# A change to a kernel

A Trainium2 kernel in Tile for eight cores. Each change is traced through the code before it is run; then its result is given, and at the end why.

## The reference

~~~python
import numpy as np
import jax
import jax.numpy as jnp
def _softmax(x, axis=-1):
    return jax.nn.softmax(x, axis=axis)
def _gelu(x):
    return jax.nn.gelu(x, approximate=True)
def _silu(x):
    return jax.nn.silu(x)
def _sigmoid(x):
    return jax.nn.sigmoid(x)
def _layernorm(x, axis=-1, eps=1e-05):
    m = jnp.mean(x, axis=axis, keepdims=True)
    v = jnp.var(x, axis=axis, keepdims=True)
    return (x - m) / jnp.sqrt(v + eps)
def _scatter_add(tgt, idx, src, axis=0):
    return tgt.at[idx].add(src)
def _segment_sum(src, seg, n):
    return jax.ops.segment_sum(src, seg, n)
kernel_name = 'mk_adj_resnorm_d2_adj_r2_4374d4'
def setup_float32(seed: int=0):
    np.random.seed(seed)
    _w = jnp.asarray
    def _rec_inputs():
        import jax
        import jax.numpy as jnp
        _gk = jax.random.key(0)
        x = 7.22e-05 + 1 * jax.random.normal(jax.random.fold_in(_gk, 1), (1354, 512), jnp.float32)
        _a = jax.random.bernoulli(jax.random.fold_in(_gk, 2), 0.0118168, (1354, 1354))
        _a = jnp.logical_or(_a, jnp.eye(1354, dtype=bool))
        _af = _a.astype(jnp.float32)
        _af = _af * jax.random.uniform(jax.random.fold_in(_gk, 3), (1354, 1354), jnp.float32, 0.05, 1)
        adj = _af
        return (x, adj)
    x, adj = _rec_inputs()
    def _L0_gnn_setup():
        import jax, jax.numpy as jnp
        import numpy as np
        N = 4096
        IN_FEATURES = 512
        OUT_FEATURES = 512
        key = jax.random.key(0)
        k_x, k_adj, k_w, k_b = jax.random.split(key, 4)
        x = jax.random.normal(k_x, (N, IN_FEATURES), dtype=jnp.float32)
        adj = jax.random.uniform(k_adj, (N, N), dtype=jnp.float32)
        stdv = 1.0 / np.sqrt(OUT_FEATURES)
        weight = jax.random.uniform(k_w, (IN_FEATURES, OUT_FEATURES), dtype=jnp.float32, minval=-stdv, maxval=stdv)
        bias = jax.random.uniform(k_b, (OUT_FEATURES,), dtype=jnp.float32, minval=-stdv, maxval=stdv)
        return {'x': x, 'adj': adj, 'weight': weight, 'bias': bias}
    _L0_gnn_all = _L0_gnn_setup()
    _L0_gnn_in = {k: v for k, v in _L0_gnn_all.items() if k in ('weight', 'bias')}
    del _L0_gnn_all
    def _L1_gnn_setup():
        import jax, jax.numpy as jnp
        import numpy as np
        N = 4096
        D = 512
        def adjacent_mat(adj):
            adj = adj + jnp.eye(adj.shape[0], dtype=adj.dtype)
            deg = jnp.sum(adj, axis=1)
            dinv = jnp.where(deg > 0, deg ** (-0.5), 0.0).astype(adj.dtype)
            return dinv[:, None] * adj * dinv[None, :]
        key = jax.random.key(0)
        k1, k2 = jax.random.split(key)
        x = jax.random.normal(k1, (N, D), dtype=jnp.float32)
        Coefficient2 = 1e-08 * jnp.ones((N, N), dtype=jnp.float32)
        A = jax.random.uniform(k2, (N, N), dtype=jnp.float32)
        return {'x': x, 'Coefficient2': Coefficient2, 'A': A}
    _L1_gnn_all = _L1_gnn_setup()
    _L1_gnn_in = {k: v for k, v in _L1_gnn_all.items() if k in ()}
    del _L1_gnn_all
    return {'x': x, 'adj': adj, 'L0_gnn_weight': _L0_gnn_in['weight'], 'L0_gnn_bias': _L0_gnn_in['bias']}
def reference_float32(x, adj, L0_gnn_weight, L0_gnn_bias):
    import jax
    import jax.numpy as jnp
    def _L0_gnn_ref(x, adj, weight, bias):
        import jax, jax.numpy as jnp
        import numpy as np
        N = 4096
        IN_FEATURES = 512
        OUT_FEATURES = 512
        support = jnp.matmul(x, weight)
        output = jnp.matmul(adj, support)
        return output + bias
    def _L1_gnn_ref(x, Coefficient2, A):
        import jax, jax.numpy as jnp
        import numpy as np
        N = 4096
        D = 512
        def adjacent_mat(adj):
            adj = adj + jnp.eye(adj.shape[0], dtype=adj.dtype)
            deg = jnp.sum(adj, axis=1)
            dinv = jnp.where(deg > 0, deg ** (-0.5), 0.0).astype(adj.dtype)
            return dinv[:, None] * adj * dinv[None, :]
        A_c = jax.lax.stop_gradient(A)
        adj = adjacent_mat((A_c + A_c.T) * 0.5)
        y = Coefficient2 @ adj
        y = y @ x
        return y
    x = _layernorm(x + _L0_gnn_ref(x, adj, L0_gnn_weight, L0_gnn_bias), axis=-1)
    x = _layernorm(x + _L1_gnn_ref(x, adj, adj), axis=-1)
    return x
_drawn_inputs = setup_float32
def setup_float32(seed=0):
    import zlib
    import numpy as np
    out = dict(_drawn_inputs(seed))
    spreads = {}
    factors = {}
    for name, (base, spread) in spreads.items():
        noise = np.random.default_rng([zlib.crc32(name.encode()), seed]).standard_normal(out[name].shape)
        drawn = base * np.exp(spread * noise) if base else spread * noise
        out[name] = jnp.asarray(drawn.astype(out[name].dtype))
    for name, factor in factors.items():
        out[name] = (out[name] * factor).astype(out[name].dtype)
    return out
def setup_inputs():
    return {k: jnp.asarray(v).astype(jnp.bfloat16) for k, v in setup_float32(0).items()}
def reference(**inputs):
    out = reference_float32(**{k: v.astype(jnp.float32) for k, v in inputs.items()})
    return jax.tree.map(lambda v: v.astype(jnp.bfloat16), out)
~~~

## The kernel

This version passes the check below.

~~~python
from concourse import mybir
import concourse.bass as bass
from concourse.masks import make_identity
from concourse.libnrt import PhysicalAddress, get_dma_mask_from_physical, logical_to_physical_core_id
ACT = mybir.ActivationFunctionType
ALU = mybir.AluOpType
AX = mybir.AxisListType
N = 1354
D = 512
H = 256
L = 171
ST = 169
MT = [(0, 128), (128, 43)]
KN = [128] * 10 + [88]
CH = [slice(0, H), slice(H, D)]
QW = 128
CQ = [slice(QW * c, QW * c + QW) for c in range(4)]
def input_shard_spec():
    return {}
def kernel(tc, ins, outs):
    nc = tc.nc
    bf = mybir.dt.bfloat16
    f32 = mybir.dt.float32
    A, x, W, b = ins["adj"], ins["x"], ins["L0_gnn_weight"], ins["L0_gnn_bias"]
    out = outs[0]
    G = [list(range(8))]
    def dram(h, off, dims):
        return bass.AP(tensor=h[:, :].tensor, offset=off, ap=[list(d) for d in dims])
    def sub(t, off, dims):
        a = t[:]
        return bass.AP(tensor=a.tensor, offset=a.offset + off, ap=[list(a.ap[0])] + [list(d) for d in dims])
    with (
        tc.sbuf_pool(name="sb", bufs=1) as sb,
        tc.psum_pool(name="ps", bufs=1) as ps,
    ):
        def pt_bank():
            return ps.tile([128, 512], f32, name="pt", bufs=2)
        def pu_bank():
            return ps.tile([128, 512], f32, name="pu", bufs=6)
        def pair(nm, dt, w=D):
            return [sb.tile([m, w], dt, name=f"{nm}{i}") for i, (_, m) in enumerate(MT)]
        arow = [sb.tile([128, N], bf, name=f"arow{i}") for i in range(2)]
        xrow1 = sb.tile([128, D], bf, name="xrow1")
        xm = sb.tile([128, 8, D], bf, name="xm")
        xt = sb.tile([128, 2, D], bf, name="xt")
        xz = sb.tile([128, D], bf, name="xz")
        acol = sb.tile([128, 10, L], bf, name="acol")
        acolz = sb.tile([88, L], bf, name="acolz")
        ws = [sb.tile([128, 2, D], bf, name=f"ws{j}") for j in range(2)]
        e0 = sb.tile([128, 128], bf, name="e0")
        pad = sb.tile([88, 7], f32, name="pad")
        mkz = sb.tile([88, 1], f32, name="mkz")
        mask = mkz[:]
        cm = sb.tile([128, 8], f32, name="cm")
        ones = sb.tile([128, 128], bf, name="ones")
        epst = sb.tile([128, 1], f32, name="epst")
        warm = sb.tile([128, 1], f32, name="warm")
        ident = sb.tile([128, 128], bf, name="ident")
        idt = sb.tile([128, 129], bf, name="idt")
        id1 = sb.tile([128, 44], bf, name="id1")
        idb = sb.tile([128, 43], bf, name="idb")
        arp = [sb.tile([128, 3, 128], bf, name=f"arp{i}") for i in range(2)]
        art = sb.tile([128, 10, L], bf, name="art")
        artz = sb.tile([88, L], bf, name="artz")
        asum = sb.tile([128, 10, L], bf, name="asum")
        asumz = sb.tile([88, L], bf, name="asumz")
        ut = sb.tile([128, 4, L], bf, name="ut")
        one_f = sb.tile([128, 1], f32, name="one_f")
        csum = sb.tile([128, 11, 2], f32, name="csum")
        junk = sb.tile([43, N], bf, name="junk")
        rsum = sb.tile([128, 2], f32, name="rsum")
        cpx = sb.tile([128, 8, 2], f32, name="cpx")
        cpy = sb.tile([43, 8, 2], f32, name="cpy")
        dd = sb.tile([128, 2], f32, name="dd")
        dg = sb.tile([128, 2], f32, name="dg")
        dinv = sb.tile([128, 2], f32, name="dinv")
        pen = sb.tile([128, 2], f32, name="pen")
        dhalf = sb.tile([128, 2], f32, name="dhalf")
        x1 = [sb.tile([128, D], bf, name=f"x1{i}") for i in range(2)]
        zr = pair("zr", bf)
        zd = pair("zd", f32)
        tr = pair("tr", bf)
        orow = pair("or", bf)
        Z, T = [[[sb.tile([128, 8, QW], bf, name=f"{nm}m{c}") for c in range(4)],
                 [sb.tile([128, 2, H], bf, name=f"{nm}t{h}") for h in range(2)],
                 [sb.tile([88, H], bf, name=f"{nm}z{h}") for h in range(2)]] for nm in "zt"]
        o0 = [sb.tile([128, 8, H], bf, name=f"o0{k}") for k in range(2)]
        o1 = sb.tile([43, 8, D], bf, name="o1")
        shared = [t[:] for fam in (Z, T) for ts in fam for t in ts] + [o0[0][:], o0[1][:], o1[:], cpx[:], cpy[:]]
        with (
            tc.collective(replica_groups=G, shared_outs=shared, sems=18) as cc,
            tc.manual_schedule(),
        ):
            xv = x[:1352, :].rearrange("(r l) f -> l r f", r=8)
            nc.scalar.dma_start(out=xm[:, 0:2, :], in_=xv[0:128, 0:2, :])
            pid = nc.sync.partition_id()
            pid_pe = nc.tensor.partition_id()
            pid_act = nc.scalar.partition_id()
            nc.vector.memset(ones[:], 1.0)
            nc.vector.memset(arow[1][:], 0.0)
            nc.vector.memset(epst[:], 1e-5)
            nc.vector.memset(xrow1[:], 0.0)
            nc.vector.memset(xz[64:], 0.0)
            nc.sync.dma_start(out=arow[0][:, 0:680], in_=A[bass.ds(pid * ST, 128), 0:680])
            nc.scalar.dma_start(out=arow[1][:43], in_=A[bass.ds(pid_act * ST + 128, 43), :])
            nc.sync.dma_start(out=arow[0][:, 680:N], in_=A[bass.ds(pid * ST, 128), 680:N])
            nc.sync.dma_start(out=xm[:, 2:5, :], in_=xv[0:128, 2:5, :])
            nc.sync.dma_start(out=xm[:, 5:8, :], in_=xv[0:128, 5:8, :])
            nc.sync.dma_start(out=xt[:].rearrange("p k f -> p (k f)"), in_=dram(x, 128 * D, [[ST * D, 8], [2 * D, 16], [1, 2 * D]]))
            nc.sync.dma_start(out=xz[:88], in_=dram(x, 160 * D, [[ST * D, 8], [D, 11], [1, D]]))
            nc.sync.dma_start(out=xz[96:97], in_=b[:].unsqueeze(0))
            for j in range(2):
                nc.sync.dma_start(out=ws[j][:], in_=W[256 * j:256 * j + 256, :].rearrange("(k p) f -> p k f", p=128))
            nc.sync.dma_start(out=xrow1[:43], in_=x[bass.ds(pid * ST + 128, 43), :])
            nc.vector.memset(one_f[:], 1.0)
            nc.vector.memset(e0[:], 0.0)
            nc.vector.memset(e0[96:97], 1.0)
            nc.vector.memset(rsum[:], 0.0)
            nc.vector.memset(dd[:], 0.0)
            nc.scalar.activation(warm[:], epst[:], ACT.Sqrt)
            make_identity(nc, ident[:])
            nc.gpsimd.memset(pad[:], 1.0)
            nc.gpsimd.affine_select(out=pad[:], in_=pad[:], compare_op=ALU.is_ge, fill=0.0, base=-9, pattern=[[-11, 7]], channel_multiplier=1)
            nc.gpsimd.affine_select(out=pad[:], in_=pad[:], compare_op=ALU.is_ge, fill=0.0, base=10, pattern=[[11, 7]], channel_multiplier=-1)
            nc.vector.tensor_reduce(mkz[:], pad[:], axis=AX.X, op=ALU.add)
            nc.vector.memset(cm[:], 0.0)
            nc.vector.memset(cm[:41], 1.0)
            nc.vector.memset(cm[:43, 7:8], 1.0)
            nc.vector.tensor_scalar(mkz[:], mkz[:], -1.0, 1.0, op0=ALU.mult, op1=ALU.add)
            nc.vector.tensor_copy(idt[:, 0:1], ones[:, 0:1])
            nc.vector.tensor_copy(idt[:, 1:129], ident[:])
            nc.vector.tensor_copy(id1[:, 0:43], ident[:, 0:43])
            nc.vector.tensor_copy(idb[:], ident[:, 0:43])
            nc.gpsimd.memset(x1[1][:], 0.0)
            def AT(q):
                return art[:, q, :] if q < 10 else artz[:]
            def AS(q):
                return asum[:, q, :] if q < 10 else asumz[:]
            def kt(fam, c, q):
                if q < 8:
                    return fam[0][c][:, q, :]
                w = slice(c % 2 * QW, c % 2 * QW + QW)
                return fam[1][c // 2][:, q - 8, w] if q < 10 else fam[2][c // 2][:, w]
            class Stage:
                def __init__(self, mat, fam, nm, own, bank):
                    self.mat, self.fam, self.bank, self.own = mat, fam, bank, own
                    self.sa = [sb.tile([128, 2, 128], bf, name=f"sa{nm}{h}") for h in range(2)]
                    for t in self.sa:
                        nc.gpsimd.memset(t[:], 0.0)
                    self.pms, self.pas = {}, {}
                def out(self, c):
                    return self.pms[c][:, 0:QW]
                def main(self, c, qs):
                    if c not in self.pms:
                        self.pms[c] = pu_bank()
                    for q in qs:
                        nc.tensor.matmul(self.out(c), lhsT=self.mat(q)[:, 0:128], rhs=kt(self.fam, c, q), start=(q == 0), stop=(q == 10))
                def own_main(self, c):
                    nc.tensor.matmul(self.out(c), lhsT=ident[:], rhs=self.own[0][:, CQ[c]], start=False, stop=False)
                def tail(self, c, qs=range(11)):
                    h, g = divmod(c, 2)
                    if h not in self.pas:
                        self.pas[h] = self.bank()
                    p = self.pas[h][:, 64 * g:64 * g + 43]
                    for q in qs:
                        nc.tensor.matmul(p, lhsT=kt(self.fam, c, q), rhs=self.mat(q)[:, 128:L], start=(g == 0 and q == 0), stop=(q == 10), skip_group_check=True)
                def tail_out(self, h, copy):
                    copy(self.sa[h][:, :, 0:43], self.pas[h][:, 0:128].rearrange("p (g c) -> p g c", g=2)[:, :, 0:43])
                def back(self, h):
                    p = pu_bank()[:, 0:H]
                    for g in range(2):
                        if self.own is not None:
                            nc.tensor.matmul(p[:, CQ[g]], lhsT=ident[:], rhs=self.own[1][:, CQ[2 * h + g]], start=True, stop=False)
                        nc.tensor.matmul(p[:, CQ[g]], lhsT=self.sa[h][:, g, :], rhs=ident[:], start=(self.own is None), stop=True)
                    return p[:43]
            K8, KR = list(range(8)), [8, 9, 10]
            s2 = Stage(AS, Z, "t", None, pu_bank)
            s3 = Stage(AT, T, "y", x1, pt_bank)
            def spin(n, w=None):
                r = ones[:] if w is None else w
                pw = pu_bank()[:, 0:QW]
                for _ in range(n):
                    nc.tensor.matmul(pw, lhsT=ones[:], rhs=r, start=True, stop=True)
            spin(18)
            def arT_in(i, q):
                return arow[i][:, ST * q:ST * q + 128] if q < 8 else arp[i][:, q - 8, :KN[q]]
            def perm(i):
                nc.vector.tensor_copy(arp[i][:, 0:2, :].rearrange("p q (r s) -> p q r s", r=8), sub(arow[i], 128, [[1, 2], [ST, 8], [2, 16]]))
                nc.vector.tensor_copy(arp[i][:, 2, 0:88].rearrange("p (r s) -> p r s", r=8), sub(arow[i], 160, [[ST, 8], [1, 11]]))
            nc.scalar.copy(id1[:, 43:44], cm[:, bass.ds(pid_act, 1)])
            def tr_mm(i, q, k, pt):
                m = 129 if i == 0 else 44
                p = pt[:, 256 * k + 129 * i:256 * k + 129 * i + m]
                nc.tensor.matmul(p[:KN[q]], lhsT=arT_in(i, q), rhs=(idt if i == 0 else id1)[:], start=True, stop=True)
            def tr_out(n, qs, pt):
                if qs == (10,):
                    nc.vector.tensor_scalar(artz[:], pt[:88, 1:172], mask, None, op0=ALU.mult)
                    nc.vector.tensor_copy(csum[:88, 10, :], bass.AP(tensor=pt[:88].tensor, offset=pt[:88].offset, ap=[list(pt[:88].ap[0]), [172, 2]]))
                    return
                src = pt[:].rearrange("p (k f) -> p k f", k=2)[:, :, 1:172]
                cs = sub(pt, 0, [[256, 2], [172, 2]])
                if n % 2 == 0:
                    nc.scalar.copy(art[:, qs[0]:qs[0] + 2, :], src)
                    nc.scalar.copy(csum[:, qs[0]:qs[0] + 2, :], cs)
                else:
                    nc.vector.tensor_copy(art[:, qs[0]:qs[0] + 2, :], src)
                    nc.vector.tensor_copy(csum[:, qs[0]:qs[0] + 2, :], cs)
            tps = [((q, q + 1), pu_bank() if q < 6 else pt_bank()) for q in (0, 2, 4, 6, 8)] + [((10,), pu_bank())]
            for grp_ in (tps[:2], tps[2:4]):
                for i in range(2):
                    for qs, pt in grp_:
                        for k, q in enumerate(qs):
                            tr_mm(i, q, k, pt)
                for qs, pt in grp_:
                    tr_out(qs[0] // 2, qs, pt)
                if grp_[0][0][0] == 0:
                    perm(1)
                    perm(0)
            def xk(q, ft):
                c = slice(ft * 128, ft * 128 + 128)
                if q < 8:
                    return xm[:, q, c]
                return xt[:, q - 8, c] if q < 10 else xz[:88, c]
            def u_part(q):
                for ft in range(4):
                    nc.tensor.matmul(pu[ft][:, :L], lhsT=xk(q, ft), rhs=AT(q), start=(q == 0), stop=False)
            pu = [pu_bank() for _ in range(4)]
            for q in range(3):
                u_part(q)
            for n, (qs, pt) in enumerate(tps[4:]):
                for k, q in enumerate(qs):
                    for i in range(2):
                        tr_mm(i, q, k, pt)
                tr_out(n, qs, pt)
            nc.vector.tensor_reduce(rsum[:, 0:1], arow[0][:], axis=AX.X, op=ALU.add)
            nc.scalar.activation(junk[:], arow[1][:43], ACT.Copy, accum_out=rsum[:43, 1:2])
            cc.remote_dma_broadcast_einops(cpx[:], csum[:, 0:8, :], remote_sem=cc.sems[12], rearrange="R p S f -> S p R f")
            cc.remote_dma_broadcast_einops(cpy[0:32], csum[:, 8:10, :], remote_sem=cc.sems[12], rearrange="R (S s) q f -> S (s q) R f", sizes={"s": 16})
            cc.remote_dma_broadcast_einops(cpy[32:43], csum[:88, 10, :], remote_sem=cc.sems[12], rearrange="R (S s) f -> S s R f", sizes={"s": 11})
            nc.gpsimd.memset(acol[0:1, 0, 0:1], 0.0)
            nc.gpsimd.memset(acol[0:1, 4, 0:1], 0.0)
            nc.gpsimd.memset(acol[0:1, 8, 0:1], 0.0)
            av = A[:1352, :].rearrange("(r l) f -> l r f", r=8)
            for k in (0, 4):
                nc.sync.dma_start(out=acol[:, k:k + 4, :], in_=av[0:128, k:k + 4, bass.ds(pid * ST, L)])
            for k in range(2):
                nc.sync.dma_start(out=acol[:, 8 + k, :], in_=bass.AP(tensor=A[:, :].tensor, offset=A[128 + k:129 + k, bass.ds(pid * ST, L)].offset, ap=[[ST * N, 8], [2 * N, 16], [1, L]]))
            nc.sync.dma_start(out=acolz[:], in_=bass.AP(tensor=A[:, :].tensor, offset=A[160:161, bass.ds(pid * ST, L)].offset, ap=[[ST * N, 8], [N, 11], [1, L]]))
            for q in range(3, 8):
                u_part(q)
            for ft in range(4):
                for q in range(8, 11):
                    nc.tensor.matmul(pu[ft][:, :L], lhsT=xk(q, ft), rhs=AT(q), start=False, stop=(q == 10))
                if ft % 2:
                    nc.scalar.copy(ut[:, ft, :], pu[ft][:, :L])
                else:
                    nc.vector.tensor_copy(ut[:, ft, :], pu[ft][:, :L])
            cc.wait_inc(cc.sems[12], 48, acquire=[cpx[:], cpy[:]])
            nc.vector.tensor_reduce(dd[:, 0:1], cpx[:], axis=AX.XY, op=ALU.add)
            nc.vector.tensor_reduce(dd[:43, 1:2], cpy[:], axis=AX.XY, op=ALU.add)
            nc.vector.tensor_tensor(dd[:], dd[:], rsum[:], op=ALU.add)
            nc.vector.tensor_scalar(dd[:], dd[:], 0.5, 1.0, op0=ALU.mult, op1=ALU.add)
            nc.vector.tensor_scalar(pen[:], dd[:], 0.0, 1e36, op0=ALU.is_le, op1=ALU.mult)
            nc.vector.tensor_scalar(dg[:], dd[:], 6e-8, None, op0=ALU.max)
            nc.scalar.activation(dinv[:], dg[:], ACT.Sqrt)
            hq = [pt_bank(), pt_bank(), pu_bank()]
            hb = pu_bank()
            hh = [[(hq[0][:, 0:H], CH[0]), (hq[1][:, 0:QW], CQ[2]), (hq[2][:, 0:QW], CQ[3])],
                  [(hb[:43, CH[k]], CH[k]) for k in range(2)]]
            def h_pre(p, i, o, m, c):
                if i:
                    nc.tensor.matmul(p, lhsT=idb[:], rhs=xrow1[:, c], start=True, stop=False)
                    nc.tensor.matmul(p, lhsT=e0[:, :m], rhs=xz[:, c], start=False, stop=False)
                    return
                nc.tensor.matmul(p, lhsT=e0[:], rhs=xz[:, c], start=True, stop=False)
                nc.tensor.matmul(p, lhsT=ident[:], rhs=xm[:, bass.ds(pid_pe, 1), c].rearrange("p a f -> p (a f)"), start=False, stop=False)
            def h_main(p, i, o, m, c, fts=range(4)):
                for ft in fts:
                    nc.tensor.matmul(p, lhsT=ut[:, ft, o:o + m], rhs=ws[ft // 2][:, ft % 2, c], start=False, stop=(ft == 3))
            hg = [(p, i, o, m, c) for i, (o, m) in enumerate(MT) for p, c in hh[i]]
            h_pre(*hg[0])
            h_main(*hg[0], fts=(0, 1))
            for g in hg[1:3]:
                h_pre(*g)
                h_main(*g, fts=(0, 1))
            for g in hg[:3]:
                h_main(*g, fts=(2, 3))
            for g in hg[3:]:
                h_pre(*g)
                h_main(*g)
            st = [sb.tile([m, 3 - i, 6], f32, name=f"sta{i}") for i, (_, m) in enumerate(MT)]
            mv = [sb.tile([m, 2], f32, name=f"mva{i}") for i, (_, m) in enumerate(MT)]
            rs, nb, rd, nd = [[sb.tile([m, 1], f32, name=f"{nm}a{i}") for i, (_, m) in enumerate(MT)] for nm in ("rs", "nb", "rd", "nd")]
            def sq(i):
                m = MT[i][1]
                nc.vector.bn_aggr(mv[i][:], st[i][:])
                nc.scalar.activation(rd[i][:], mv[i][:, 1:2], ACT.Sqrt, bias=pen[:m, i:i + 1], scale=dg[:m, i:i + 1])
                nc.scalar.activation(rs[i][:], mv[i][:, 1:2], ACT.Sqrt, bias=epst[:m])
            def zscale(i):
                m = MT[i][1]
                nc.vector.reciprocal(rd[i][:], rd[i][:])
                w = QW if i == 0 else H
                nc.vector.tensor_scalar(zr[i][:m, 0:w], hh[i][0][0][:, 0:w], mv[i][:, 0:1], rd[i][:], op0=ALU.subtract, op1=ALU.mult)
                nc.vector.scalar_tensor_tensor(nd[i][:], mv[i][:, 0:1], -1.0, rd[i][:], op0=ALU.mult, op1=ALU.mult)
                if i == 0:
                    nc.scalar.activation(zr[i][:m, w:H], hh[i][0][0][:, w:H], ACT.Identity, bias=nd[i][:], scale=rd[i][:])
                for p, c in hh[i][1:]:
                    nc.scalar.activation(zr[i][:m, c], p, ACT.Identity, bias=nd[i][:], scale=rd[i][:])
            def asum_q(e, q, n=2):
                e.tensor_tensor(asum[:, q:q + n, :], art[:, q:q + n, :], acol[:, q:q + n, :], op=ALU.add)
            def x1_scale(i):
                nc.vector.reciprocal(rs[i][:], rs[i][:])
                yield
                nc.vector.scalar_tensor_tensor(nb[i][:], mv[i][:, 0:1], -1.0, rs[i][:], op0=ALU.mult, op1=ALU.mult)
                yield
            nc.vector.bn_stats(st[0][:, 0, :], hh[0][0][0])
            for k in range(1, 3):
                nc.vector.bn_stats(st[0][:, k, :], hh[0][k][0])
            nc.vector.scalar_tensor_tensor(pen[:], dg[:], 1e-5, pen[:], op0=ALU.mult, op1=ALU.add)
            sq(0)
            asum_q(nc.vector, 0)
            asum_q(nc.vector, 2)
            zscale(0)
            for k in range(2):
                nc.vector.bn_stats(st[1][:, k, :], hh[1][k][0])
            nc.vector.reciprocal(dinv[:], dinv[:])
            sq(1)
            nc.vector.scalar_tensor_tensor(dinv[:], dd[:], 0.0, dinv[:], op0=ALU.is_gt, op1=ALU.mult)
            asum_q(nc.vector, 4)
            asum_q(nc.vector, 8)
            zscale(1)
            xs = [x1_scale(i) for i in range(2)]
            next(xs[1])
            next(xs[0])
            next(xs[1])
            nc.vector.scalar_tensor_tensor(asumz[:], acolz[:], mask, artz[:], op0=ALU.mult, op1=ALU.add)
            nc.vector.tensor_scalar(dhalf[:], dinv[:], 0.5, None, op0=ALU.mult)
            next(xs[0])
            def send_main(src, fam, c, sem):
                cc.remote_dma_broadcast_einops(fam[0][c][:], src[0][:, CQ[c]], remote_sem=sem, repeat="R p f -> S p R f")
            def send_tail(src, fam, h, sem):
                cc.remote_dma_broadcast_einops(fam[1][h][:], src[1][0:32, CH[h]], remote_sem=sem, repeat="R (s q) f -> S (R s) q f", sizes={"s": 16})
                cc.remote_dma_broadcast_einops(fam[2][h][:], src[1][32:43, CH[h]], remote_sem=sem, repeat="R s f -> S (R s) f")
            def sends(src, fam, sems, order):
                for kind, c in order:
                    if kind == "m":
                        send_main(src, fam, c, sems[c])
                    else:
                        send_tail(src, fam, c, sems[4 + c])
            def waits(fam, sems):
                for c in range(4):
                    cc.wait_inc(sems[c], 16, acquire=[fam[0][c][:]])
                for h in range(2):
                    cc.wait_inc(sems[4 + h], 32, acquire=[fam[1][h][:], fam[2][h][:]])
            asum_q(nc.gpsimd, 6, 1)
            sends(zr, Z, cc.sems[0:6], (("m", 0), ("m", 1), ("m", 2)))
            asum_q(nc.gpsimd, 7, 1)
            sends(zr, Z, cc.sems[0:6], (("t", 0), ("m", 3), ("t", 1)))
            waits(Z, cc.sems[0:6])
            spin(20, xm[:, 0, 0:QW])
            def x1_out(i, ks):
                for k in ks:
                    p, c = hh[i][k]
                    nc.scalar.activation(x1[i][:MT[i][1], c], p, ACT.Identity, bias=nb[i][:], scale=rs[i][:])
            def t_main(c):
                nc.vector.scalar_tensor_tensor(tr[0][:, CQ[c]], s2.out(c), dhalf[:, 0:1], zd[0][:, CQ[c]], op0=ALU.mult, op1=ALU.add)
            def t_tail(h):
                nc.vector.scalar_tensor_tensor(tr[1][:, CH[h]], s2.back(h), dhalf[:43, 1:2], zd[1][:, CH[h]], op0=ALU.mult, op1=ALU.add)
            for i, (o, m) in enumerate(MT):
                nc.scalar.activation(zd[i][:], zr[i][:], ACT.Copy, scale=dinv[:m, i:i + 1])
            for c in range(2):
                s2.main(c, K8)
                s2.tail(c, K8)
            for _ in range(2):
                pu_bank()
            s2.main(2, K8)
            for c in range(2):
                s2.main(c, KR)
                t_main(c)
            for c in range(2):
                s2.tail(c, KR)
            s2.tail_out(0, nc.scalar.copy)
            x1_out(0, (2,))
            x1_out(1, (0, 1))
            x1_out(0, (0, 1))
            s2.main(3, K8)
            for c in range(2, 4):
                s2.main(c, KR)
                t_main(c)
            t_tail(0)
            s2.tail(2)
            s2.tail(3)
            s2.tail_out(1, nc.scalar.copy)
            stb = [sb.tile([m, n, 6], f32, name=f"stb{i}") for i, m, n in ((0, 128, 4), (1, 43, 2))]
            sends(tr, T, cc.sems[6:12], (("m", 0), ("m", 1), ("m", 2), ("m", 3), ("t", 0)))
            cc.wait_inc(cc.sems[6], 16, acquire=[T[0][0][:]])
            s3.main(0, K8)
            cc.wait_inc(cc.sems[7], 16, acquire=[T[0][1][:]])
            s3.main(1, K8[:3])
            t_tail(1)
            sends(tr, T, cc.sems[6:12], (("t", 1),))
            for c in range(2, 4):
                cc.wait_inc(cc.sems[6 + c], 16, acquire=[T[0][c][:]])
            for h in range(2):
                cc.wait_inc(cc.sems[10 + h], 32, acquire=[T[1][h][:], T[2][h][:]])
            def fin0(c):
                nc.vector.bn_stats(stb[0][:, c, :], s3.out(c))
            s3.main(1, K8[3:])
            s3.main(2, K8)
            for c in range(3):
                s3.own_main(c)
            s3.main(3, K8)
            s3.own_main(3)
            for c in range(4):
                s3.main(c, KR)
                fin0(c)
            for c in range(4):
                s3.tail(c)
            mv0, mv1 = [sb.tile([m, 2], f32, name=f"mvb{m}") for _, m in MT]
            r0, r1 = [sb.tile([m, 1], f32, name=f"rsb{m}") for _, m in MT]
            n0, n1 = [sb.tile([m, 1], f32, name=f"nbb{m}") for _, m in MT]
            def scales(mv, r, n):
                nc.vector.reciprocal(r[:], r[:])
                nc.vector.scalar_tensor_tensor(n[:], mv[:, 0:1], -1.0, r[:], op0=ALU.mult, op1=ALU.mult)
            nc.vector.bn_aggr(mv0[:], stb[0][:])
            nc.scalar.activation(r0[:], mv0[:, 1:2], ACT.Sqrt, bias=epst[:])
            s3.tail_out(0, nc.vector.tensor_copy)
            s3.tail_out(1, nc.scalar.copy)
            scales(mv0, r0, n0)
            for c in range(4):
                if c % 2:
                    nc.scalar.activation(orow[0][:, CQ[c]], s3.out(c), ACT.Identity, bias=n0[:], scale=r0[:])
                else:
                    nc.vector.tensor_scalar(orow[0][:, CQ[c]], s3.out(c), r0[:], n0[:], op0=ALU.mult, op1=ALU.add)
            p1 = []
            for h in range(2):
                p1.append(s3.back(h))
                if h == 0:
                    pu_bank()
            for h in range(2):
                nc.vector.bn_stats(stb[1][:, h, :], p1[h])
            nc.vector.bn_aggr(mv1[:], stb[1][:])
            nc.scalar.activation(r1[:], mv1[:, 1:2], ACT.Sqrt, bias=epst[:43])
            scales(mv1, r1, n1)
            nc.scalar.activation(orow[1][:, CH[0]], p1[0], ACT.Identity, bias=n1[:], scale=r1[:])
            nc.vector.tensor_scalar(orow[1][:, CH[1]], p1[1], r1[:], n1[:], op0=ALU.mult, op1=ALU.add)
            def to_rank0(src, dst, sems):
                for arm in tc.SwitchCoreId([mybir.EngineType.Pool]):
                    rank = arm.logical % 8
                    base = arm.logical - rank
                    phys = [logical_to_physical_core_id(base % 128 + r, arm.node_id_4, trn_type="TRN2") for r in range(8)]
                    masks = [get_dma_mask_from_physical(p, phys[0]) for p in phys]
                    pa = PhysicalAddress.from_phys(phys[0], node_id=arm.node_id_4)
                    if rank:
                        for s_, d_, sem in zip(src, dst, sems):
                            n_ = 41 if d_.shape[0] == 43 and rank < 7 else d_.shape[0]
                            cc.remote_dma(d_[0:n_, rank, :], s_[0:n_], remote_sem=sem, pid=pa.pnc, routing_id=pa.rid, dma_engine_mask=masks[rank])
                    else:
                        for d_, sem in zip(dst, sems):
                            cc.wait_inc(sem, sum(bin(k).count("1") for k in masks[1:]), acquire=[d_])
            ov = out[:1352, :].rearrange("(r l) f -> l r f", r=8)
            with tc.If(pid == 0):
                nc.sync.dma_start(out=out[0:128, :], in_=orow[0][:])
            rows = [slice(0, 48), slice(48, 128)]
            to_rank0([orow[0][r, c] for c in CH for r in rows], [o0[k][r] for k in range(2) for r in rows], cc.sems[13:17])
            for k, c in enumerate(CH):
                for j, r in enumerate(rows):
                    with tc.If(pid == 0):
                        nc.sync.dma_start(out=ov[r, 1:8, c], in_=o0[k][r, 1:8, :])
            to_rank0([orow[1][:]], [o1[:]], cc.sems[17:18])
            with tc.If(pid == 0):
                nc.sync.dma_start(out=ov[128:169, 1:8], in_=o1[:41, 1:8])
                nc.sync.dma_start(out=out[1352:1354, :], in_=o1[41:43, 7, :])
                nc.sync.dma_start(out=out[128:169, :], in_=orow[1][:41])
~~~

## The check

Each version is built for the chip and then run in the instruction-level simulator with its race detector on. The run must end, and the outputs must be finite and agree with the reference within bounds. A version can fail by a data race, a semaphore race, a deadlock, NaN or inf, wrong values, a read of memory that it has not written, or a refusal by the build. The simulator fills memory that was never written with NaN and refuses most reads of bytes that still belong to an earlier tile. Tile gives a tile its slot at its first write; tiles of one tag take their slots in the order in which the code first writes them, while other ready work may be reordered; a deadlock over slots is found when the kernel is built. The race detector takes semaphore waits and drains, with what follows from them, as order. Queue order serves between TensorE's matmuls and transposes, except in the row-tile case below; on another engine it does not order a compute instruction's write after an earlier compute instruction's read, whatever the distance. It also counts as data races, when nothing orders them, two engines on one PSUM bank and 32-partition quadrant, reads included; two matmuls from different row tiles of one tiling mode into one bank and quadrant; and two Pool instructions in which different Q7 cores both read or both write the same 16 partitions, the cores being counted from each operand's start partition. A wait on an engine's compute instruction covers its earlier compute instructions. Most reads of SBUF or PSUM bytes last written under another tensor's name are refused, padding included.

## Change 1, to the kernel above

~~~diff
--- before.py
+++ after.py
@@ -93,21 +93,21 @@
         ):
             xv = x[:1352, :].rearrange("(r l) f -> l r f", r=8)
             nc.scalar.dma_start(out=xm[:, 0:2, :], in_=xv[0:128, 0:2, :])
+            nc.scalar.dma_start(out=xz[:88], in_=dram(x, 160 * D, [[ST * D, 8], [D, 11], [1, D]]))
             pid = nc.sync.partition_id()
             pid_pe = nc.tensor.partition_id()
             pid_act = nc.scalar.partition_id()
             nc.vector.memset(ones[:], 1.0)
+            nc.vector.memset(xz[64:], 0.0)
             nc.vector.memset(arow[1][:], 0.0)
             nc.vector.memset(epst[:], 1e-5)
             nc.vector.memset(xrow1[:], 0.0)
-            nc.vector.memset(xz[64:], 0.0)
             nc.sync.dma_start(out=arow[0][:, 0:680], in_=A[bass.ds(pid * ST, 128), 0:680])
             nc.scalar.dma_start(out=arow[1][:43], in_=A[bass.ds(pid_act * ST + 128, 43), :])
             nc.sync.dma_start(out=arow[0][:, 680:N], in_=A[bass.ds(pid * ST, 128), 680:N])
-            nc.sync.dma_start(out=xm[:, 2:5, :], in_=xv[0:128, 2:5, :])
-            nc.sync.dma_start(out=xm[:, 5:8, :], in_=xv[0:128, 5:8, :])
+            for k in (2, 4, 6):
+                nc.sync.dma_start(out=xm[:, k:k + 2, :], in_=xv[0:128, k:k + 2, :])
             nc.sync.dma_start(out=xt[:].rearrange("p k f -> p (k f)"), in_=dram(x, 128 * D, [[ST * D, 8], [2 * D, 16], [1, 2 * D]]))
-            nc.sync.dma_start(out=xz[:88], in_=dram(x, 160 * D, [[ST * D, 8], [D, 11], [1, D]]))
             nc.sync.dma_start(out=xz[96:97], in_=b[:].unsqueeze(0))
             for j in range(2):
                 nc.sync.dma_start(out=ws[j][:], in_=W[256 * j:256 * j + 256, :].rearrange("(k p) f -> p k f", p=128))
@@ -260,9 +260,6 @@
             nc.vector.tensor_reduce(dd[:43, 1:2], cpy[:], axis=AX.XY, op=ALU.add)
             nc.vector.tensor_tensor(dd[:], dd[:], rsum[:], op=ALU.add)
             nc.vector.tensor_scalar(dd[:], dd[:], 0.5, 1.0, op0=ALU.mult, op1=ALU.add)
-            nc.vector.tensor_scalar(pen[:], dd[:], 0.0, 1e36, op0=ALU.is_le, op1=ALU.mult)
-            nc.vector.tensor_scalar(dg[:], dd[:], 6e-8, None, op0=ALU.max)
-            nc.scalar.activation(dinv[:], dg[:], ACT.Sqrt)
             hq = [pt_bank(), pt_bank(), pu_bank()]
             hb = pu_bank()
             hh = [[(hq[0][:, 0:H], CH[0]), (hq[1][:, 0:QW], CQ[2]), (hq[2][:, 0:QW], CQ[3])],
@@ -280,11 +277,11 @@
             hg = [(p, i, o, m, c) for i, (o, m) in enumerate(MT) for p, c in hh[i]]
             h_pre(*hg[0])
             h_main(*hg[0], fts=(0, 1))
-            for g in hg[1:3]:
-                h_pre(*g)
-                h_main(*g, fts=(0, 1))
-            for g in hg[:3]:
-                h_main(*g, fts=(2, 3))
+            h_pre(*hg[1])
+            h_pre(*hg[2])
+            h_main(*hg[0], fts=(2, 3))
+            h_main(*hg[1])
+            h_main(*hg[2])
             for g in hg[3:]:
                 h_pre(*g)
                 h_main(*g)
@@ -314,6 +311,9 @@
                 nc.vector.scalar_tensor_tensor(nb[i][:], mv[i][:, 0:1], -1.0, rs[i][:], op0=ALU.mult, op1=ALU.mult)
                 yield
             nc.vector.bn_stats(st[0][:, 0, :], hh[0][0][0])
+            nc.vector.tensor_scalar(pen[:], dd[:], 0.0, 1e36, op0=ALU.is_le, op1=ALU.mult)
+            nc.vector.tensor_scalar(dg[:], dd[:], 6e-8, None, op0=ALU.max)
+            nc.scalar.activation(dinv[:], dg[:], ACT.Sqrt)
             for k in range(1, 3):
                 nc.vector.bn_stats(st[0][:, k, :], hh[0][k][0])
             nc.vector.scalar_tensor_tensor(pen[:], dg[:], 1e-5, pen[:], op0=ALU.mult, op1=ALU.add)
~~~

### Trace

1. The diff, hunk by hunk.
   - First hunk, xz: the load of `xz[:88]` moves from the sync queue, where it stood after the xt load, to the scalar queue as its second DMA. `nc.vector.memset(xz[64:], 0.0)` moves up to second among the vector memsets. The bias load into `xz[96:97]` stays on sync.
   - First hunk, xm: two loads of three blocks become three loads of two, `k in (2, 4, 6)`.
   - Second and fourth hunks: the lines that form pen, dg and `dinv = Sqrt(dg)` move from after dd is formed to after the first `bn_stats`.
   - Third hunk: the TensorE order of the groups hg[0..2], in PSUM banks hq[0], hq[1] and hq[2] (tags pt, pt, pu).
   - No semaphore index, tag, buffer count or shape of a tile changes.

2. The xm split. k = 2 writes blocks 2 and 3, k = 4 writes 4 and 5, k = 6 writes 6 and 7, and the scalar queue's DMA still writes 0 and 1. All eight blocks are covered once. Each source `xv[0:128, k:k + 2, :]` has the shape of its destination `[128, 2, 512]`. Both sides keep 128 partitions outermost. Nothing is left unwritten.

3. The xz writers, in the new code order:
   - `nc.scalar.dma_start(out=xz[:88], ...)` writes partitions 0 to 87 with rows of x.
   - `nc.vector.memset(xz[64:], 0.0)` writes partitions 64 to 127 with zero.
   - `nc.sync.dma_start(out=xz[96:97], in_=b...)` writes partition 96.

   In the old code the memset came first, so the load put x over 64 to 87 and the zeros remained on 88 to 127. Now the load and the memset overlap on partitions 64 to 87 with the opposite order. Does anything order them, and which one stays?

4. The dependence tracker follows the accesses in the order in which the code issues them, and it orders a write after an earlier write of the same bytes. The memset therefore waits for the full completion of the DMA and then writes. The Trainium skill says that a DMA's full increment of 16 means that all its data has landed, so that wait is sufficient and the pair is not a race. `tc.manual_schedule()` keeps the written order, and no raw wait is written for these bytes in the passing code either, so the automatic edges serve there. The final content is: 0 to 63 x, 64 to 95 zero, 96 the bias, 97 to 127 zero. No later line reloads 64 to 87.

5. Do the lost rows matter? The source is `dram(x, 160 * D, [[ST * D, 8], [D, 11], [1, D]])`, so partition 11r + j holds x row 169r + 160 + j.
   - Partition 64 is r = 5, j = 9, and 65 is r = 5, j = 10.
   - Partitions 66 to 76 are r = 6, j = 0 to 10.
   - Partitions 77 to 87 are r = 7, j = 0 to 10.

   The mask comes from pad, which is 1 where 9 <= p - 11k <= 10 for k = 0 to 6. It zeroes j = 9 and 10 for r = 0 to 6, as these rows repeat the next rank's first rows. So 64, 65, 75 and 76 carry zero weight in artz anyway. The remaining 66 to 74 and 77 to 87 are 9 + 11 = 20 real rows: 1174 to 1182 and 1343 to 1353.

6. The consumer is `u_part` and the loop over `range(8, 11)`: at q = 10, `lhsT=xk(q, ft)` is `xz[:88, c]` and `rhs=AT(q)` is artz. With zeros in 66 to 74 and 77 to 87, the sum for ut lacks adj[:, j] * x[j] for those 20 columns on every core. No other load supplies these terms, since xm and xt cover only local rows 0 to 159 of each rank. The self term in `h_pre` comes from xm and xrow1, which are intact, so only the adjacency product is short.

7. The size of the error. Each adjacency row has density 0.0118, so a row meets about 0.24 of the 20 columns; around a fifth of the rows lose a neighbour, and the 20 rows themselves lose their diagonal term. A lost weight is 0.05 to 1, and x W has a standard deviation near 0.0255 * sqrt(512), about 0.58. The loss is thus about 0.3 on h whose spread is near 1.7: over a tenth after the layer norm, on hundreds of rows. The second layer spreads it through two more adjacency products. bf16 rounding is far smaller. The exact bounds are not printed, but an error of this kind should exceed them.

8. Could the same change give NaN or an unwritten read first? All 128 partitions of xz are written before `h_pre` reads `xz[:, c]` against e0. Partition 96 still gets the bias after the memset, and the others that e0 multiplies by zero are finite. The rows read are zeros, not stale data. Operand legality: a memset at partition 64 existed before, and a plain copy may be issued from the scalar queue.

9. Could the earlier wait close a cycle? The vector queue stalls at its second memset until the scalar queue's second DMA lands. That DMA waits on nothing. The later scalar DMA into `arow[1][:43]` waits for the memset of arow[1], which follows. The chain runs one way and ends.

10. The pen, dg and dinv move. Their input dd is complete before. The first readers are the `scalar_tensor_tensor` on pen and `sq(0)`, which uses pen and dg; both come after the new place. dinv is next read by `nc.vector.reciprocal(dinv[:], dinv[:])`, later still. Every reader keeps its writer ahead of it in code order.

11. The TensorE order. hg[0] opens hq[0] with start=True, and ft 0, 1 then 2, 3 accumulate. hg[1] opens hq[1], hg[2] opens hq[2], and each later gets four products with stop at ft = 3. The three open groups lie in three banks, so the clearing by a `first_mm` matmul, which the Trainium skill confines to one bank and its quadrants, does not touch another. The first writes remain hq[0], hq[1], hq[2], hb, so slot order is unchanged.

12. Weighing: one certain fault, the memset of `xz[64:]` coming after the load of `xz[:88]`, which erases 20 needed rows of x on every schedule that respects the dependences. It is ordered, finite and builds, so neither a race, nor NaN, nor a refusal is expected ahead of it. The forecast is a finished run whose outputs differ from the reference.

Verdict before the run: it gives wrong values (chance of passing: 4 in 100).

### Result

The version gave wrong values.

~~~text
AssertionError: relative error 1.105804e-01 > 2e-2
assert 0.11058043882132322 < 0.02
~~~

## Trying a fix

Steps 3 to 6 found this fault. The relative error 1.105804e-01 against the bound 2e-2 fits the zeroed rows of `xz`. A repair must issue `memset(xz[64:])` before the `xz[:88]` load; moving the load keeps its scalar queue and the new vector order.

~~~diff
--- before.py
+++ after.py
@@ -94,5 +94,4 @@
             xv = x[:1352, :].rearrange("(r l) f -> l r f", r=8)
             nc.scalar.dma_start(out=xm[:, 0:2, :], in_=xv[0:128, 0:2, :])
-            nc.scalar.dma_start(out=xz[:88], in_=dram(x, 160 * D, [[ST * D, 8], [D, 11], [1, D]]))
             pid = nc.sync.partition_id()
             pid_pe = nc.tensor.partition_id()
@@ -100,4 +99,5 @@
             nc.vector.memset(ones[:], 1.0)
             nc.vector.memset(xz[64:], 0.0)
+            nc.scalar.dma_start(out=xz[:88], in_=dram(x, 160 * D, [[ST * D, 8], [D, 11], [1, D]]))
             nc.vector.memset(arow[1][:], 0.0)
             nc.vector.memset(epst[:], 1e-5)
~~~

The load now waits for the memset and leaves x on partitions 0 to 87, zeros on 88 to 95 and 97 to 127, and the bias on 96. The scalar queue waits for two vector memsets that depend on nothing, so no cycle arises. The remaining risk is a second fault hidden by the wrong values, in the reordered matmuls or the moved `pen`, `dg` and `dinv` lines; their readers still follow their writers, so a pass is expected. Chance of passing: 93 in 100.

The patched version passed the check.

The run confirms that the order of the two writers was the fault; the patched version was not run on a chip. The patch cures it. It gives up the load's start ahead of the memset and keeps its early place on the scalar queue. "must issue" is too strong: a reload of 64 to 87 after the memset would also serve. No hunk was tested alone.

## Why change 1 failed

The rule comes from the dependence order that the code itself sets: of two overlapping writes the one written later stays, so an initialising fill must precede the load whose bytes it shares. The passing kernel was protected by that order. The written order itself destroys the data, so a chip would compute the same wrong sum (not run there).

The trace in hindsight. Steps 3 to 6 decided it.

One slip, in step 6: "The consumer is `u_part` and the loop" is false. `u_part` is called only for q = 0 to 7 and never reads xz there; q = 10 is handled by the `range(8, 11)` loop alone. The finding stands.

Step 4 took it that the overlapping writes get an edge and that `tc.manual_schedule()` keeps the order; the message, a finite error and no race, agrees with both. Step 7 lacked the bound, which the message gives. That the moves of pen, dg and dinv, the TensorE order and the xm split together do no harm under the check is shown by the patched version, which keeps them.

To carry over. When a load or the memset that pads its tile moves, intersect their partition ranges and check which one is now written last. Then count which of the overwritten rows a later product uses with non-zero weight.
